# A change to a kernel

A Trainium2 kernel in raw Bass. Each change is traced through the code before it is run; then its result is given, and at the end why.

## The inputs

From the reference program:

~~~python
kernel_name = 'mk_flamingo_gated_d2_seqx_r4_d6b766'
~~~

The reference program's inputs, by name, type and shape:

~~~text
x: float32 [2, 1024, 256]
ctx_1024: float32 [2, 77, 256]
mask_BxS2_bk0: bool [2, 77]
g_xattn: float32 [2]
g_ffn: float32 [2]
L0_xattn_ln_x_g: float32 [256]
L0_xattn_ln_x_b: float32 [256]
L0_xattn_ln_l_g: float32 [256]
L0_xattn_ln_l_b: float32 [256]
L0_xattn_q_gamma: float32 [64]
L0_xattn_k_gamma: float32 [64]
L0_xattn_W_q: float32 [256, 256]
L0_xattn_W_kv: float32 [256, 512]
L0_xattn_W_out: float32 [256, 256]
L0_xattn_b_out: float32 [256]
L0_ffn_W_fc: float32 [1024, 256]
L0_ffn_W_proj: float32 [256, 1024]
L1_xattn_Wq: float32 [256, 1024]
L1_xattn_bq: float32 [1024]
L1_xattn_Wk: float32 [256, 1024]
L1_xattn_bk: float32 [1024]
L1_xattn_Wv: float32 [256, 1024]
L1_xattn_bv: float32 [1024]
L1_xattn_Wo: float32 [1024, 256]
L1_xattn_bo: float32 [256]
L1_xattn_ln_gamma: float32 [256]
L1_xattn_ln_beta: float32 [256]
L1_ffn_Wr: float32 [256, 8]
L1_ffn_br: float32 [8]
L1_ffn_ln_g: float32 [256]
L1_ffn_ln_b: float32 [256]
L1_ffn_W1: float32 [8, 256, 1024]
L1_ffn_b1: float32 [8, 1024]
L1_ffn_W2: float32 [8, 1024, 256]
L1_ffn_b2: float32 [8, 256]
~~~

## The kernel

This version passes the check below. Parts that the changes do not touch are left out, as marked.

~~~python
from contextlib import ExitStack
import numpy as np
import concourse.bass as bass
from concourse import mybir
F32 = mybir.dt.float32
F32R = mybir.dt.float32r
U8 = mybir.dt.uint8
U32 = mybir.dt.uint32
I32 = mybir.dt.int32
ALU = mybir.AluOpType
ACT = mybir.ActivationFunctionType
AX = mybir.AxisListType
ds = bass.ds
P = 128
B, S, D = 2, 1024, 256
KC = D // P
NT = B * S // P
GT = 4
GN = GT * P
NG = NT // GT
BG = NG // B
C = 77
H0, E0 = 4, 64
KEYS = S + C
KPAD = KEYS + 1
KT = S // P + 1
# ... lines 27 to 29 left out
HK = H1 * C
HC = -(-HK // P)
E = 8
ROW = D + 4
# ... lines 34 to 39 stand in the diff
def spike_edges(steps=5, beta=0.9, threshold=1.0):
    f = np.float32
# ... lines 42 to 48 left out
    for n in range(1, steps + 1):
        lo, hi = f(0), f(4)
        while np.nextafter(lo, hi) < hi:
            mid = f((lo + hi) / 2)
            lo, hi = (mid, hi) if spikes(mid) < n else (lo, mid)
# ... lines 54 to 72 left out
    def __init__(self, eng, sem, base=0):
        self.eng, self.sem, self.base, self.n = eng, sem, base, 0
# ... lines 75 to 82 left out
def layers_kernel(nc, t):
    ctx = ExitStack()
    floats = {}
    def sb(where, name, shape, dt=F32):
        floats[id(where)] = floats.get(id(where), 0) + 8 * -(-int(np.prod(shape[1:])) // 8)
        return where.enter_context(nc.sbuf_tensor(name, shape, dt))
    sem = lambda name: ctx.enter_context(nc.semaphore(name))
    PS = ctx.enter_context(nc.psum_tensor("PS", [P, 8, 512], F32))
    PSf = PS[:].rearrange("p k n -> p (k n)")
    XR = sb(ctx, "XR", [P, NT, ROW])
    X = XR[:, :, 0:D]
    ident = sb(ctx, "ident", [P, P])
    ones33 = sb(ctx, "ones33", [33, P], F32R)
# ... lines 96 to 98 left out
    minus_half = sb(ctx, "minus_half", [P, 32])
# ... lines 100 to 112 left out
    fill = sb(ctx, "fill", [P, ROW])
# ... lines 114 to 117 left out
    expert_of = sb(ctx, "expert_of", [P, SLOTS], I32)
    leg = sb(ctx, "leg", [P, KC])
# ... lines 120 to 131 stand in the diff
    lnlg = sb(att, "lnlg", [P, KC])
    lnlb = sb(att, "lnlb", [P, KC])
    lnxg = sb(att, "lnxg", [P, KC])
# ... lines 135 to 157 stand in the diff
    keysT = sb(late, "keysT", [P, FC, B, 2, C])
    vwn = sb(late, "vwn", [C, H1, D])
    Zf = Z[:].rearrange("p s d -> p (s d)")
    ctxT = Zf[:, 0:KC * B * C].rearrange("p (k b c) -> p k b c", k=KC, b=B)
    bqz = Zf[:, KC * B * C:KC * B * C + FC * 33].rearrange("p (c n) -> p c n", c=FC)
# ... lines 163 to 236 left out
    sems = lambda names: [sem(name) for name in names.split()]
    (ctx_in, wts_in, vec_in, l1_in, moe_in, fold_in, vwo_done, vwo_read, ffn_in, vw_in, cross_in, w1_in, w2_in,
# ... lines 239 to 256 stand in the diff
     lif_step, lif_done) = sems(
         "g_bn g_stats rsg_var g_rstd g_z g_zT g_zT_ready h_done relu_ready h_ready y_done lif_step "
         "lif_done")
    (c_bn, c_stats, c_var, c_rstd, c_z, c_zT, c_zT_ready, c_zT_low, c_zb, x_beta, sc_done, c_max, sc_read,
     pexp_ready, c_sum, pnorm_ready, tp_done, tp_act, pvc_done, res_ready, r_bn, r_stats, r_var, r_rstd,
     r_own, x3_ready, x3_copied, x3T_done, x3T_ready, lg_done, lg_ready, x3_stats, x3_meanvar, x3_var,
     x3_once) = sems(
# ... lines 264 to 268 left out
    (e_z, e_zT, e_zT_ready, g1_done, he_act, he_dve, heT_done, heT_act, heT_dve, e_token, e_biased, g2_done,
     oe_ready) = sems(
# ... lines 271 to 275 left out
    out_rows = [sem(f"out_rows{k}") for k in range(2)]
    VECS = 12
# ... lines 278 to 284 stand in the diff
        for g in range(NG):
            dve.wait_ge(x_in[g], 16)
            for i in range(GT * g, GT * g + GT):
                own.add(dve.bn_stats(stats[:, i, :], X[:, i, :]))
# ... lines 289 to 321 left out
        own = Count(pool, pool_own)
# ... lines 323 to 335 left out
    def normalize(dve, b, u):
# ... lines 337 to 339 left out
        for s in range(GT if u < BG else 1):
            row = X[:, b * (S // P) + GT * u + s, :] if u < BG else ctxn[:, b, :]
            at = b * (S // P) + GT * u + s if u < BG else b + NT
# ... lines 343 to 345 left out
    def dve_project(dve, b):
        item = lambda i: b * ITEMS + i
        normalize(dve, b, 0)
        for i in range(ITEMS + 2):
            p = i % 2
            if i < ITEMS:
                dve.wait_ge(sq_ready, item(i) + 1)
                dve.tensor_reduce(ssum[:, p, :], sq[:, p, :].rearrange("p (h e) -> p h e", e=E0), AX.X, ALU.add) \
                   .then_inc(ssum_ready, 1)
# ... lines 355 to 374 stand in the diff
                h = 2 * H0
                rows = PS[:, 2 + i % 3, :].rearrange("p (h e) -> p h e", e=E0)
                dve.tensor_tensor(qk2[:, p, :, :, :], rows.unsqueeze(2).to_broadcast([P, h, 2, E0]),
                                  rrms[:, p, :].unsqueeze(2).unsqueeze(3).to_broadcast([P, h, 2, E0]), ALU.mult) \
                   .then_inc(qk2_ready, 1)
            if i == 0 or i == GT:
                normalize(dve, b, 1 + i // GT)
    def act_project(act, b):
        item = lambda i: b * ITEMS + i
        def scale_rows(u):
            act.wait_ge(zT_done, UNITS * b + u + 1)
            n, g, c = (GN, lnlg, lnlb) if u < BG else (P, lnxg, lnxb)
            for k in range(KC):
                last = act.activation(lnT[:, k, 0:n], PS[:, k, 0:n], ACT.Identity, bias=c[:, k:k + 1],
                                      scale=g[:, k:k + 1])
            last.then_inc(lnT_ready, 1)
        scale_rows(0)
        for i in range(ITEMS + 2):
# ... lines 393 to 402 stand in the diff
                scale_rows(2)
            if i >= 2:
# ... lines 405 to 421 stand in the diff
                row = X[:, b * (S // P) + GT * g + s, :]
                last = pool.tensor_tensor(row, row, boutb[:], ALU.add)
            last.then_inc(bias_added, 1)
    def pe_project(pe, b):
        item = lambda i: b * ITEMS + i
        def turn_rows(u):
            pe.wait_ge(z_ready, UNITS * b + u + 1)
            if u > 0:
                pe.wait_ge(lnT_ready, UNITS * b + u)
# ... lines 431 to 433 left out
            last.then_inc(zT_done, 1)
        def qkv(i):
            s, p = i % GT, i % 2
            pe.wait_ge(lnT_ready, UNITS * b + i // GT + 1)
            if i >= 3:
                pe.wait_ge(qk2_ready, item(i) - 2)
            for k in range(KC):
                last = pe.matmul(PS[:, 2 + i % 3, :], lnT[:, k, s * P:s * P + P], wqkv[:, k, 0:2 * D],
# ... lines 442 to 448 stand in the diff
            last.then_inc(v_done, 1)
        def turn_heads(i):
            pe.wait_ge(qk2_ready, item(i) + 1)
            if i >= 1:
                pe.wait_ge(low_ready, item(i))
# ... lines 454 to 456 left out
            last.then_inc(qkT_done, 1)
        turn_rows(0)
        for i in range(ITEMS + 2):
            if i < ITEMS:
                qkv(i)
            if i == 3 or i == 7:
# ... lines 463 to 670 stand in the diff
        for k in range(KC):
            for b in range(B):
                last = pe.transpose(PS[:, k0, (k * B + b) * P:(k * B + b) * P + P], ctxn[:, b, k * P:k * P + P], ident[:])
        bank.filled(last)
        for c2 in range(0, FC, 2):
            k0 = bank.to_fill()
            for c in range(2):
                for k in range(KC):
                    at = (c * KC + k) * P
# ... lines 680 to 682 left out
        for w in (wk1, wv1):
            for c in range(FC):
                k0 = bank.to_fill()
# ... lines 686 to 705 left out
        for k in range(KC):
            for c4 in range(0, FC, 4):
                k0 = bank.to_fill()
# ... lines 709 to 711 left out
        for c2 in range(0, FC, 2):
            k0 = bank.to_fill()
            for c in range(2):
                for k in range(KC):
                    at = (c * KC + k) * P
# ... lines 717 to 720 left out
    def act_fold(act):
        vw_bank = Ring(act, vwo_done, vwo_read, VWO_BANKS)
        for b in range(B):
            if b > 0:
                act.wait_ge(vw_out[b - 1], 16)
            for h in range(H1):
                k0 = vw_bank.to_read()
# ... lines 728 to 735 stand in the diff
        bank.read(dve.tensor_copy(ctxT[:].rearrange("p k b c -> p (k b) c"),
                                  PS[:, k0, :].rearrange("p (a n) -> p a n", n=P)[:, :, 0:C]))
        for c2 in range(0, FC, 2):
            k0 = bank.to_read()
            bank.read(dve.tensor_copy(wqT[:, c2:c2 + 2, :], PS[:, k0, :].rearrange("p (c n) -> p c n", c=2)))
# ... lines 741 to 744 left out
        for c in range(FC):
            k0 = bank.to_read()
            for a in range(2):
                lo = slice(a * E0, a * E0 + E0)
# ... lines 749 to 751 left out
        for c in range(FC):
            k0 = bank.to_read()
            bank.read(dve.tensor_scalar(valsT[:, c, :, :], PS[:, k0, 0:B * C].rearrange("p (b c) -> p b c", b=B),
                                        bv1[:, c:c + 1], None, ALU.add))
        for c in range(FC):
# ... lines 757 to 763 left out
            k0 = bank.to_read()
            sums = PS[:, k0, 0:2 * B * C].rearrange("p (b n) -> p b n", b=B)
# ... lines 766 to 769 left out
        for k in range(KC):
            for c4 in range(0, FC, 4):
                k0 = bank.to_read()
                high, low = (w[:, k, c4 * P:c4 * P + 4 * P] for w in (wfcH, wfcL))
                own.add(dve.tensor_copy(high, PS[:, k0, :]))
                own.wait()
                bank.read(dve.tensor_tensor(low, PS[:, k0, :], high.bitcast(F32), ALU.subtract))
        for c2 in range(0, FC, 2):
            k0 = bank.to_read()
            bank.read(dve.tensor_copy(wprojT[:, c2:c2 + 2, :], PS[:, k0, :].rearrange("p (c n) -> p c n", c=2)))
# ... lines 780 to 786 stand in the diff
            sp.wait_ge(vwo_read, H1 * b + H1)
            rows = t["vw_rows"][b]
            sp.dma_start(rows.rearrange("(h c) n -> c h n", c=C), vwn[:]).then_inc(vw_out[b], 16)
# ... lines 790 to 924 left out
        def scores(n, b, p):
            pe.wait_ge(c_zT_low, n + 1)
            if exists(n - 1):
                pe.wait_ge(sc_read, 2 * n)
            for i, (c0, c1) in enumerate(SCORES):
                for z, w in ((zcH, kwH), (zcH, kwL), (zcL, kwH)):
                    for k in range(KC):
                        pe.matmul(PS[:, 1 + i, 0:c1 - c0], z[:, p, k * P:k * P + P], w[:, k, b, c0:c1],
                                  start=w is kwH and z is zcH and k == 0, stop=False)
                last = pe.matmul(PS[:, 1 + i, 0:c1 - c0], ones33[:], kc[:, b, c0:c1], start=False, stop=True)
                if i == 0 or i == len(SCORES) - 1:
                    last.then_inc(sc_done, 1)
        def turn_probs(n, p):
            pe.wait_ge(pnorm_ready, 2 * n + 2)
            for c, (c0, c1) in enumerate(ctx_chunks):
                ins = pe.transpose(PS[0:c1 - c0, 4 + c // 4, c % 4 * P:c % 4 * P + P], pc[:, p, c0:c1], ident[:])
            ins.then_inc(tp_done, 1)
        def values(n, b, p):
            if exists(n - 1):
                pe.wait_ge(res_ready, n)
            pe.wait_ge(tp_act, 4 * n + 4)
            for c, (c0, c1) in enumerate(ctx_chunks):
                r = c1 - c0
                ins = pe.matmul(PS[:, 7, 0:D], pcT[0:r, c, :], vw[0:r, b, c, :], start=c == 0, stop=c == HC - 1)
            ins.then_inc(pvc_done, 1)
# ... lines 950 to 1101 left out
        def numerators(n, p, part):
            h0, h1 = PARTS[part]
            act.wait_ge(sc_read, 2 * n + part + 1)
            pr = pc[:, p, h0 * C:h1 * C]
            act.activation(pr, pr, ACT.Exp).then_inc(pexp_ready, 1)
# ... lines 1107 to 1189 left out
    def pool_consts(pool):
        pool.memset(fill[:], NO_TOKEN).then_inc(const_set, 1)
        pool.memset(upper[:], 1.0).then_inc(const_set, 1)
        pool.memset(onesq[:], 1.0).then_inc(const_set, 1)
        pool.iota(iotas[:, 0, 0:E], pattern=[[1, E]], base=-E, channel_multiplier=0,
                  allow_small_or_imprecise_dtypes=True).then_inc(const_set, 1)
        pool.iota(iotas[:, 1, 0:SLOTS], pattern=[[1, SLOTS]], base=0, channel_multiplier=0,
                  allow_small_or_imprecise_dtypes=True).then_inc(const_set, 1)
        pool.iota(iotas[:, 2, 0:NT], pattern=[[P, NT]], base=0, channel_multiplier=1,
                  allow_small_or_imprecise_dtypes=True).then_inc(const_set, 1)
# ... lines 1200 to 1205 stand in the diff
            pool.dma_start(rows[:, n0:n1, :], fill[:].unsqueeze(1).to_broadcast([P, n1 - n0, ROW]))                 .then_inc(out_rows[p], 16)
    flat = lambda v: v.rearrange("p t e -> p (t e)")
    def pe_route(pe):
        pe.wait_ge(x3T_ready, NT)
        pe.wait_ge(sc_read, 2 * NT)
        pe.wait_ge(const_set, 7)
# ... lines 1212 to 1221 left out
        own = Count(dve, route_own)
# ... lines 1223 to 1281 left out
        tiles, at, step = small(1), 2, 1
# ... lines 1283 to 1485 left out
        for lo in (0, E0):
# ... lines 1487 to 1494 left out
        sp_experts(sp)
    @block.gpsimd
# ... lines 1497 to 1502 stand in the diff
                           pattern=[[-1, P]], channel_multiplier=1).then_inc(ident_set, 1)
        pool_norm(pool)
        pool_consts(pool)
        pool.wait_ge(wts_in, 64)
        pool.wait_ge(tanh_ready, 1)
        pool.tensor_scalar(wout[:], wout[:], tg[:, 0:1], None, ALU.mult).then_inc(wout_scaled, 1)
# ... lines 1509 to 1517 stand in the diff
        pool_cross(pool)
        pool_route(pool)
        pool_experts(pool)
    @block.scalar
    def _(act):
        def column(dst, name, k, done=vec_in):
            act.dma_start(dst, t[name].rearrange("(k p) -> p k", k=k),
                          allow_slow_non_contiguous=True).then_inc(done, 16)
        act.dma_start(gates[:, 0:2], t["g_xattn"].partition_broadcast(P)).then_inc(vec_in, 16)
        act.dma_start(gates[:, 2:4], t["g_ffn"].partition_broadcast(P)).then_inc(vec_in, 16)
        act.dma_start(boutb[:], t["L0_xattn_b_out"].partition_broadcast(P)).then_inc(vec_in, 16)
        column(lnlg[:], "L0_xattn_ln_l_g", KC)
        column(lnlb[:], "L0_xattn_ln_l_b", KC)
        column(lnxg[:], "L0_xattn_ln_x_g", KC)
        column(lnxb[:], "L0_xattn_ln_x_b", KC)
# ... lines 1533 to 1539 stand in the diff
        act.dma_start(b1[:], t["L1_ffn_b1"].rearrange("e (c p) -> p e c", p=P),
                      allow_slow_non_contiguous=True).then_inc(moe_in, 16)
# ... lines 1542 to 1548 stand in the diff
        act_ffn(act)
# ... lines 1550 to 1552 left out
    @block.tensor
# ... lines 1554 to 1562 stand in the diff
        pe_ffn(pe)
# ... lines 1564 to 1567 left out
    def _(dve):
# ... lines 1569 to 1577 stand in the diff
        dve.memset(ones33[32:33, :].bitcast(F32), 1.0).then_inc(ones_set, 1)
# ... lines 1579 to 1589 stand in the diff
        dve.wait_ge(tg_ready, 1)
# ... lines 1591 to 1615 left out
~~~

## The check

Each version is built for the chip and then run in the instruction-level simulator with its race detector on. The run must end, and the outputs must be finite and agree with the reference within bounds. A version can fail by a data race, a semaphore race, a deadlock, NaN or inf, wrong values, a read of memory that it has not written, or a refusal by the build. The simulator fills memory that was never written with NaN and refuses most reads of bytes that still belong to an earlier tile.

## Change 1, to the kernel above

~~~diff
--- before.py
+++ after.py
@@ -34,6 +34,8 @@
 GATE, TOKEN, MEAN, ROOT = D, D + 1, D + 2, D + 3
 SLOTS = (B * S - E) // P + E
 NO_TOKEN = 4096.0
+MASKROW = 64
+SHIFT = 96
 LN_EPS = 1e-5
 RMS_EPS = 1e-8
 MASKED = 1e30
@@ -120,12 +122,15 @@
     leb = sb(ctx, "leb", [P, KC])
     b1 = sb(ctx, "b1", [P, E, FC])
     att = ExitStack()
-    QS = sb(att, "QS", [P, BG, H0, GN], F32R)
-    KH = sb(att, "KH", [P, H0, KPAD], F32R)
-    KL = sb(att, "KL", [P, H0, KPAD], F32R)
-    VHL = sb(att, "VHL", [P, KT, H0, 2, E0], F32R)
-    prob = sb(att, "prob", [P, 2, GT, KEYS])
-    OT = sb(att, "OT", [P, 2, GN])
+    QA = sb(att, "QA", [P, BG, H0, GN], F32R)
+    QB = sb(att, "QB", [P, BG, H0, GN], F32R)
+    KA = sb(att, "KA", [P, H0, KPAD], F32R)
+    KB = sb(att, "KB", [P, H0, KPAD], F32R)
+    V = sb(att, "V", [P, KT, H0, E0])
+    NM = sb(att, "NM", [P, 2, 2, SHIFT + GT], F32R)
+    identr = sb(att, "identr", [P, P], F32R)
+    blocks = sb(att, "blocks", [P, GT, P])
+    onecol = sb(att, "onecol", [P, 1])
     wqkv = sb(att, "wqkv", [P, KC, 3 * D])
     wout = sb(att, "wout", [P, H0, D])
     boutb = sb(att, "boutb", [P, D])
@@ -135,23 +140,23 @@
     lnxb = sb(att, "lnxb", [P, KC])
     qgam = sb(att, "qgam", [P, 1])
     kgam = sb(att, "kgam", [P, 1])
-    masku = sb(att, "masku", [1, B, C], U8)
-    maskr = sb(att, "maskr", [1, B, C + 1], F32R)
+    masku = sb(att, "masku", [P, B, C], U8)
     ssum = sb(att, "ssum", [P, 2, 2 * H0])
     rms2 = sb(att, "rms2", [P, 2, 2 * H0])
     rrms = sb(att, "rrms", [P, 2, 2 * H0])
-    nmax = sb(att, "nmax", [P, 2, GT])
-    lsum = sb(att, "lsum", [P, 2, GT])
-    rl = sb(att, "rl", [P, 2, GT])
+    scratch = sb(att, "scratch", [P, 4])
+    rl = sb(att, "rl", [P, 2, 2, GT])
     proj_buffers = ExitStack()
     lnT = sb(proj_buffers, "lnT", [P, KC, GN])
     sq = sb(proj_buffers, "sq", [P, 2, 2 * D])
     qk2 = sb(proj_buffers, "qk2", [P, 2, 2 * H0, 2, E0])
     proj_buffers.close()
     att_buffers = ExitStack()
-    PB = 4
-    PH = sb(att_buffers, "PH", [P, PB, GN], F32R)
-    PL = sb(att_buffers, "PL", [P, PB, GN], F32R)
+    EB = 4
+    EX = sb(att_buffers, "EX", [P, EB, 2, GN])
+    sumP = sb(att_buffers, "sumP", [P, 2, GN])
+    sumD = sb(att_buffers, "sumD", [P, 2, GN])
+    OT = sb(att_buffers, "OT", [P, 2, GN])
     att_buffers.close()
     att.close()
     late = ExitStack()
@@ -239,18 +244,18 @@
      b2_in, scattered) = sems(
          "ctx_in wts_in vec_in l1_in moe_in fold_in vwo_done vwo_read ffn_in vw_in cross_in w1_in w2_in b2_in "
          "scattered")
-    (ident_set, zero_set, half_set, mask_set, ones_set, const_set, tanh_ready, gam_scaled,
+    (ident_set, zero_set, half_set, ones_set, const_set, tanh_ready, gam_scaled,
      wout_scaled, tg_ready, lnb_scaled, waited_pool, waited_dve, dve_own, route_own) = sems(
-         "ident_set zero_set half_set mask_set ones_set const_set tanh_ready gam_scaled "
+         "ident_set zero_set half_set ones_set const_set tanh_ready gam_scaled "
          "wout_scaled tg_ready lnb_scaled waited_pool waited_dve dve_own route_own")
-    (g_zT_low, fold_own, stats_ready, rstd_ready, pool_own, root_in, root_out, z_ready, zT_done, lnT_ready, qkv_done, v_done, v_high, v_low, sq_ready,
-     ssum_ready, rms_mean, rrms_ready, qk2_ready, qkT_done, high_ready, low_ready, bias_added) = sems(
-         "g_zT_low fold_own stats_ready rstd_ready pool_own root_in root_out z_ready zT_done lnT_ready qkv_done v_done v_high v_low sq_ready "
-         "ssum_ready rms_mean rrms_ready qk2_ready qkT_done high_ready low_ready bias_added")
-    (s_done, max_ready, exp_done, t_done, tile_high, tile_low, pv_done, ot_ready, proj_done, rl_ready,
-     proj_added) = sems(
-         "s_done max_ready exp_done t_done tile_high tile_low pv_done ot_ready proj_done rl_ready "
-         "proj_added")
+    (g_zT_low, fold_own, stats_ready, rstd_ready, pool_own, root_in, root_out, z_ready, zT_done, lnT_ready, qkv_done, v_done, v_ready, sq_ready,
+     ssum_ready, rms_mean, rrms_ready, qk2_ready, qkT_done, high_ready, low_ready, keys_ready, bias_added) = sems(
+         "g_zT_low fold_own stats_ready rstd_ready pool_own root_in root_out z_ready zT_done lnT_ready qkv_done v_done v_ready sq_ready "
+         "ssum_ready rms_mean rrms_ready qk2_ready qkT_done high_ready low_ready keys_ready bias_added")
+    (rows_set, s_done, max_ready, shift_done, shift_ready, st_done, exp_done, pv_done, pool_summed,
+     dve_summed, sum_done, rl_ready, ot_ready, proj_done, proj_added) = sems(
+         "rows_set s_done max_ready shift_done shift_ready st_done exp_done pv_done pool_summed "
+         "dve_summed sum_done rl_ready ot_ready proj_done proj_added")
     (fold_done, fold_read, zeroed, kc_high) = sems(
          "fold_done fold_read zeroed kc_high")
     (g_bn, g_stats, rsg_var, g_rstd, g_z, g_zT, g_zT_ready, h_done, relu_ready, h_ready, y_done,
@@ -278,7 +283,8 @@
     ITEMS = S // P + 1
     UNITS = BG + 1
     LAST = ITEMS - 1
-    MP = BG * H0
+    PAIRS0 = BG * H0 // 2
+    PP = PAIRS0 * B
     key_rows = lambda j: P if j < KT - 1 else C
     def dve_norm(dve):
         own = Count(dve, dve_own)
@@ -355,20 +361,17 @@
                 dve.wait_ge(ssum_ready, item(i) + 1)
                 dve.tensor_scalar(rms2[:, p, :], ssum[:, p, :], 1.0 / E0, RMS_EPS ** 2, ALU.mult, ALU.max) \
                    .then_inc(rms_mean, 1)
-                dve.wait_ge(v_high, item(i) + 1)
-                v = PS[:, 5, 0:D].rearrange("p (h e) -> p h e", h=H0)
-                dve.tensor_tensor(VHL[:, i, :, 1, :], v, VHL[:, i, :, 0, :].bitcast(F32), ALU.subtract).then_inc(v_low, 1)
             if i >= 2:
                 j, s = i - 2, (i - 2) % GT
                 dve.wait_ge(high_ready, item(j) + 1)
                 if j < LAST:
-                    low = QS[E0:P, j // GT, :, s * P:s * P + P]
-                    dve.scalar_tensor_tensor(low, PS[E0:P, 6, :].rearrange("p (h n) -> p h n", h=H0), qgam[E0:P, :],
+                    low = QB[0:E0, j // GT, :, s * P:s * P + P]
+                    dve.scalar_tensor_tensor(low, PS[0:E0, 6, :].rearrange("p (h n) -> p h n", h=H0), qgam[0:E0, :],
                                              low.bitcast(F32), ALU.mult, ALU.subtract)
                 w = P if j < LAST else C + 1
-                cols = slice(j * P, j * P + w)
-                dve.scalar_tensor_tensor(KL[:, :, cols], PS[:, 7, :].rearrange("p (h n) -> p h n", h=H0)[:, :, 0:w],
-                                         kgam[:, :], KH[:, :, cols].bitcast(F32), ALU.mult, ALU.subtract) \
+                low = KB[E0:P, :, j * P:j * P + w]
+                dve.scalar_tensor_tensor(low, PS[E0:P, 7, :].rearrange("p (h n) -> p h n", h=H0)[:, :, 0:w],
+                                         kgam[E0:P, :], low.bitcast(F32), ALU.mult, ALU.subtract) \
                    .then_inc(low_ready, 1)
             if i < ITEMS:
                 dve.wait_ge(rrms_ready, item(i) + 1)
@@ -393,10 +396,12 @@
             p = i % 2
             if i < ITEMS:
                 act.wait_ge(qkv_done, item(i) + 1)
+                if i >= 2:
+                    act.wait_ge(ssum_ready, item(i) - 1)
                 act.activation(sq[:, p, :], PS[:, 2 + i % 3, :], ACT.Square).then_inc(sq_ready, 1)
                 act.wait_ge(v_done, item(i) + 1)
-                act.activation(VHL[:, i, :, 0, :], PS[:, 5, 0:D].rearrange("p (h e) -> p h e", h=H0), ACT.Copy) \
-                   .then_inc(v_high, 1)
+                act.activation(V[:, i, :, :], PS[:, 5, 0:D].rearrange("p (h e) -> p h e", h=H0), ACT.Copy) \
+                   .then_inc(v_ready, 1)
             if i == 3:
                 scale_rows(1)
             if i == 7:
@@ -405,17 +410,24 @@
                 j, s = i - 2, (i - 2) % GT
                 act.wait_ge(qkT_done, item(j) + 1)
                 if j < LAST:
-                    act.activation(QS[:, j // GT, :, s * P:s * P + P], PS[:, 6, :].rearrange("p (h n) -> p h n", h=H0),
-                                   ACT.Copy, scale=qgam[:, :])
+                    queries = PS[:, 6, :].rearrange("p (h n) -> p h n", h=H0)
+                    act.activation(QB[:, j // GT, :, s * P:s * P + P], queries, ACT.Copy, scale=qgam[:, :])
+                    act.activation(QA[0:E0, j // GT, :, s * P:s * P + P], queries[0:E0], ACT.Copy, scale=qgam[0:E0, :])
                 w = P if j < LAST else C + 1
-                act.activation(KH[:, :, j * P:j * P + w],
+                act.activation(KB[:, :, j * P:j * P + w],
                                PS[:, 7, :].rearrange("p (h n) -> p h n", h=H0)[:, :, 0:w],
                                ACT.Copy, scale=kgam[:, :]).then_inc(high_ready, 1)
     def pool_project(pool, b):
-        for i in range(ITEMS):
+        for i in range(ITEMS + 2):
             p = i % 2
-            pool.wait_ge(rms_mean, b * ITEMS + i + 1)
-            pool.tensor_tensor(rrms[:, p, :], rms2[:, p, :], minus_half[:, 0:2 * H0], ALU.pow).then_inc(rrms_ready, 1)
+            if i < ITEMS:
+                pool.wait_ge(rms_mean, b * ITEMS + i + 1)
+                pool.tensor_tensor(rrms[:, p, :], rms2[:, p, :], minus_half[:, 0:2 * H0], ALU.pow).then_inc(rrms_ready, 1)
+            if i >= 2:
+                j = i - 2
+                w = P if j < LAST else C + 1
+                pool.wait_ge(high_ready, b * ITEMS + j + 1)
+                pool.tensor_copy(KA[0:E0, :, j * P:j * P + w], KB[0:E0, :, j * P:j * P + w].bitcast(F32)).then_inc(keys_ready, 1)
         for g in range(BG):
             wait_apart(pool, z_ready, UNITS * b + g + 1, waited_pool)
             for s in range(GT):
@@ -442,7 +454,7 @@
                                  start=k == 0, stop=k == KC - 1)
             last.then_inc(qkv_done, 1)
             if i >= 1:
-                pe.wait_ge(v_low, item(i))
+                pe.wait_ge(v_ready, item(i))
             for k in range(KC):
                 last = pe.matmul(PS[:, 5, 0:D], lnT[:, k, s * P:s * P + P], wqkv[:, k, 2 * D:3 * D],
                                  start=k == 0, stop=k == KC - 1)
@@ -463,208 +475,216 @@
                 turn_rows(1 + i // GT)
             if i >= 2:
                 turn_heads(i - 2)
-    SCORES_AT = (0, 5 * 512 - KPAD)
-    KEY_CHUNKS = []
-    for at in SCORES_AT:
-        cuts = [at] + [c for c in range(512, 5 * 512, 512) if at < c < at + KPAD] + [at + KPAD]
-        KEY_CHUNKS.append([(c0 // 512, c0 % 512, c0 - at, c1 - at) for c0, c1 in zip(cuts, cuts[1:])])
-    SHARED = 2
-    TURNS = []
-    for m in range(MP):
-        order = [0, 1, 2, "out 0", 3, 4, 5, "out 1", 6, 7, 8]
-        TURNS += [(m, x) if isinstance(x, int) else (m - 1, x) for x in order if isinstance(x, int) or m > 0]
-    TURNS += [(MP - 1, "out 0"), (MP - 1, "out 1")]
-    bank_of = lambda m, x: 5 + TURNS.index((m, x)) % 2
+    CHUNKS = ((0, 512), (512, 1024), (1024, KPAD))
+    MAX_AT, ST_AT, PV_AT, OUT_AT = 0, 3, 5, 6
+    SHIFT_AT, SUM_AT = 128, 384
+    POOL_CHUNKS = 6
+    CHUNK_OF_STEP = {1: (0,), 3: (1, 2), 5: (3, 4), 7: (5, 6), 8: (7, 8)}
+    heads_of = lambda j: (2 * (j % 2), 2 * (j % 2) + 1)
+    pool_read = lambda n, c: (POOL_CHUNKS - 1) * n + max(c, 1)
+    dve_read = lambda n, c: 3 * n + (1 if c < KT - 1 else 2)
     def pe_attend(pe, b):
-        def wait_bank(m, x):
-            at = TURNS.index((m, x))
-            if at >= 2:
-                m0, x0 = TURNS[at - 2]
-                if isinstance(x0, int):
-                    pe.wait_ge(tile_low, KT * (MP * b + m0) + x0 + 1)
-                else:
-                    pe.wait_ge(proj_added, GT * (MP * b + m0) + (2 if x0 == "out 0" else 4))
-        def scores(m, s, shared):
-            g, h, p = m // H0, m % H0, s % 2
-            at = GT * m + s
-            if at >= 2:
-                pe.wait_ge(exp_done, GT * MP * b + at - 1)
-            else:
-                pe.wait_ge(low_ready, ITEMS * b + ITEMS)
-                pe.wait_ge(v_low, ITEMS * b + ITEMS)
-            q = QS[:, g, h, s * P:s * P + P]
-            for bank, c, k0, k1 in KEY_CHUNKS[p]:
-                if (bank == SHARED) == shared:
-                    masked = k1 == KPAD
-                    for k in (KH, KL):
-                        last = pe.matmul(PS[:, bank, c:c + k1 - k0], q, k[:, h, k0:k1], start=k is KH,
-                                         stop=k is KL and not masked)
-                    if masked:
-                        c += S - k0
-                        last = pe.matmul(PS[:, bank, c:c + C + 1], ones33[0:1, :], maskr[0:1, b, :], start=False, stop=True)
-            return last
-        def own_scores(m, s):
-            scores(m, s, False)
-        def shared_scores(m, pair):
-            if GT * m + 2 * pair >= 2:
-                pe.wait_ge(exp_done, GT * MP * b + GT * m + 2 * pair)
-            scores(m, 2 * pair, True)
-            scores(m, 2 * pair + 1, True).then_inc(s_done, 1)
-        def project_out(m, half):
-            n, h, x = MP * b + m, m % H0, f"out {half}"
-            wait_bank(m, x)
+        n0 = PAIRS0 * b
+        def row_scores(j, t, at):
+            n, g, h, s = n0 + j, j // 2, heads_of(j)[t // GT], t % GT
+            for k0, k1 in CHUNKS:
+                last = pe.matmul(PS[:, at + k0 // 512, 0:k1 - k0], QA[0:MASKROW + 1, g, h, s * P:s * P + P],
+                                 KA[0:MASKROW + 1, h, k0:k1], start=True, stop=True)
+            last.then_inc(s_done, 1)
+        def turn_shift(j, i):
+            n = n0 + j
+            pe.wait_ge(max_ready, 2 * GT * n + GT * i + GT)
+            pe.matmul(PS[0:SHIFT + GT, MAX_AT + 2, SHIFT_AT + i * P:SHIFT_AT + i * P + P], NM[:, n % 2, i, :], identr[:],
+                      start=True, stop=True).then_inc(shift_done, 1)
+        def key_scores(j, c):
+            n, g, r = n0 + j, j // 2, key_rows(c)
+            for i, h in enumerate(heads_of(j)):
+                if c == 0:
+                    pe.wait_ge(shift_ready, 2 * n + i + 1)
+                if n > n0 or c > 0:
+                    pe.wait_ge(exp_done, 2 * (KT * n + c) - 1 + i)
+                out, cols = PS[0:r, ST_AT + i, :], slice(c * P, c * P + r)
+                pe.matmul(out, KA[0:SHIFT + GT, h, cols], QA[0:SHIFT + GT, g, h, :], start=True, stop=False)
+                pe.matmul(out, KB[:, h, cols], QB[:, g, h, :], start=False, stop=True).then_inc(st_done, 1)
+        def values(j, c):
+            n, r = n0 + j, key_rows(c)
+            if c == 0 and n > 0:
+                pe.wait_ge(ot_ready, n)
+            pe.wait_ge(exp_done, 2 * (KT * n + c) + 2)
+            for i, h in enumerate(heads_of(j)):
+                last = pe.matmul(PS[i * E0:i * E0 + E0, PV_AT, :], V[0:r, c, h, :], EX[0:r, (KT * n + c) % EB, i, :],
+                                 start=c == 0, stop=c == KT - 1)
+            last.then_inc(pv_done, 1)
+        def sums(j):
+            n = n0 + j
+            pe.wait_ge(dve_summed, 3 * n + 3)
+            if n > 0:
+                pe.wait_ge(rl_ready, n)
+            for i in range(2):
+                for s in range(GT):
+                    last = pe.matmul(PS[:, MAX_AT + 2, SUM_AT + i * GT + s:SUM_AT + i * GT + s + 1],
+                                     sumD[:, i, s * P:s * P + P], onecol[:], start=True, stop=True)
+            last.then_inc(sum_done, 1)
+        def project_out(j, half):
+            n = n0 + j
             if half == 0:
                 pe.wait_ge(ot_ready, n + 1)
-                pe.wait_ge(wout_scaled, 1)
+                if n > 0:
+                    pe.wait_ge(proj_added, 2 * GT * n)
+            else:
+                pe.wait_ge(proj_added, 2 * GT * n + GT)
             for s in (2 * half, 2 * half + 1):
-                last = pe.matmul(PS[:, bank_of(m, x), s % 2 * D:s % 2 * D + D], OT[:, m % 2, s * P:s * P + P],
-                                 wout[:, h, :], start=True, stop=True)
+                for i, h in enumerate(heads_of(j)):
+                    lo = slice(i * E0, i * E0 + E0)
+                    last = pe.matmul(PS[:, OUT_AT + i, s % 2 * D:s % 2 * D + D], OT[lo, n % 2, s * P:s * P + P],
+                                     wout[lo, h, :], start=True, stop=True)
             last.then_inc(proj_done, 1)
-        def turn_probs(m, j):
-            n = MP * b + m
-            wait_bank(m, j)
-            for s in range(GT):
-                if j == 0:
-                    pe.wait_ge(exp_done, GT * n + s + 1)
-                last = pe.transpose(PS[0:key_rows(j), bank_of(m, j), s * P:s * P + P],
-                                    prob[:, m % 2, s, j * P:j * P + key_rows(j)], ident[:])
-            last.then_inc(t_done, 1)
-        def values(m, j):
-            n, h, r = MP * b + m, m % H0, key_rows(j)
-            if j == 0 and m > 0:
-                pe.wait_ge(ot_ready, n)
-            at = (KT * m + j) % PB
-            pe.wait_ge(tile_low, KT * n + j + 1)
-            v = VHL[0:r, j, h, :, :].rearrange("p a e -> p (a e)")
-            pe.matmul(PS[:, 7, :], v, PH[0:r, at, :], start=j == 0, stop=False)
-            pe.matmul(PS[:, 7, :], v, PL[0:r, at, :], start=False, stop=j == KT - 1).then_inc(pv_done, 1)
-        for pair in range(2):
-            own_scores(0, 2 * pair)
-            own_scores(0, 2 * pair + 1)
-            shared_scores(0, pair)
-        for m in range(MP):
-            own = (lambda s: own_scores(m + 1, s)) if m + 1 < MP else (lambda s: None)
-            shared = (lambda pair: shared_scores(m + 1, pair)) if m + 1 < MP else (lambda pair: None)
-            out = (lambda half: project_out(m - 1, half)) if m > 0 else (lambda half: None)
-            own(0)
-            turn_probs(m, 0)
-            turn_probs(m, 1)
-            own(1)
-            shared(0)
-            if m > 0:
-                values(m - 1, 7)
-                values(m - 1, 8)
-            turn_probs(m, 2)
-            values(m, 0)
-            out(0)
-            values(m, 1)
-            turn_probs(m, 3)
-            own(2)
-            turn_probs(m, 4)
-            own(3)
-            shared(1)
-            values(m, 2)
-            turn_probs(m, 5)
-            values(m, 3)
-            out(1)
-            turn_probs(m, 6)
-            values(m, 4)
-            turn_probs(m, 7)
-            values(m, 5)
-            turn_probs(m, 8)
-            values(m, 6)
-        values(MP - 1, KT - 2)
-        values(MP - 1, KT - 1)
-        for half in range(2):
-            project_out(MP - 1, half)
+        pe.wait_ge(high_ready, ITEMS * b + ITEMS)
+        pe.wait_ge(keys_ready, ITEMS * b + ITEMS)
+        pe.wait_ge(rows_set, 8 + b + 1)
+        for t in range(2 * GT):
+            if t >= 2:
+                pe.wait_ge(max_ready, 2 * GT * n0 + t - 1)
+            row_scores(0, t, MAX_AT if t % 2 == 0 else ST_AT)
+            if t == GT + 1:
+                turn_shift(0, 0)
+        turn_shift(0, 1)
+        pe.wait_ge(low_ready, ITEMS * b + ITEMS)
+        pe.wait_ge(v_ready, ITEMS * b + ITEMS)
+        for j in range(PAIRS0):
+            for c in range(KT):
+                key_scores(j, c)
+                if j + 1 < PAIRS0:
+                    if c < 2 * GT:
+                        pe.wait_ge(max_ready, 2 * GT * (n0 + j + 1) + c)
+                        row_scores(j + 1, c, MAX_AT)
+                    if c == 5:
+                        turn_shift(j + 1, 0)
+                    if c == KT - 1:
+                        turn_shift(j + 1, 1)
+                if j > 0:
+                    if c == 2:
+                        sums(j - 1)
+                        project_out(j - 1, 0)
+                    if c == 4:
+                        project_out(j - 1, 1)
+                for done in CHUNK_OF_STEP.get(c, ()):
+                    values(j, done)
+        sums(PAIRS0 - 1)
+        project_out(PAIRS0 - 1, 0)
+        project_out(PAIRS0 - 1, 1)
     def dve_attend(dve, b):
-        def row_max(m, s):
-            at = SCORES_AT[s % 2]
-            dve.wait_ge(s_done, 2 * (MP * b + m) + s // 2 + 1)
-            dve.tensor_reduce(nmax[:, m % 2, s:s + 1], PSf[:, at:at + KEYS], AX.X, ALU.max, negate=True) \
-               .then_inc(max_ready, 1)
-        def low_part(m, j):
-            n, r, at = MP * b + m, key_rows(j), (KT * m + j) % PB
-            dve.wait_ge(tile_high, KT * n + j + 1)
-            dve.tensor_tensor(PL[0:r, at, :], PS[0:r, bank_of(m, j), :], PH[0:r, at, :].bitcast(F32), ALU.subtract) \
-               .then_inc(tile_low, 1)
-        def reciprocals(m):
-            dve.wait_ge(exp_done, GT * (MP * b + m) + GT)
-            dve.reciprocal(rl[:, m % 2, :], lsum[:, m % 2, :]).then_inc(rl_ready, 1)
-        def add_out(m, half):
-            n, g = MP * b + m, m // H0
+        n0 = PAIRS0 * b
+        def row_max(j, t, at):
+            n = n0 + j
+            dve.wait_ge(s_done, 2 * GT * n + t + 1)
+            dve.tensor_reduce(NM[:, n % 2, t // GT, SHIFT + t % GT:SHIFT + t % GT + 1], PSf[:, 512 * at:512 * at + KEYS],
+                              AX.X, ALU.max, negate=True).then_inc(max_ready, 1)
+        def keep_shift(j, i):
+            n, g, h = n0 + j, j // 2, heads_of(j)[i]
+            dve.wait_ge(shift_done, 2 * n + i + 1)
+            turned = PS[SHIFT:SHIFT + GT, MAX_AT + 2, SHIFT_AT + i * P:SHIFT_AT + i * P + P]
+            dve.tensor_tensor(QA[SHIFT:SHIFT + GT, g, h, :].rearrange("p (s n) -> p s n", s=GT),
+                              turned.unsqueeze(1).to_broadcast([GT, GT, P]), blocks[SHIFT:SHIFT + GT, :, :],
+                              ALU.mult).then_inc(shift_ready, 1)
+        def sum_first(j):
+            n = n0 + j
+            dve.wait_ge(exp_done, 2 * (KT * n + KT - 2) + 2)
+            if n > 0:
+                dve.wait_ge(sum_done, n)
+            at = [(KT * n + c) % EB for c in (POOL_CHUNKS, POOL_CHUNKS + 1)]
+            dve.tensor_tensor(sumD[:], EX[:, at[0], :, :], EX[:, at[1], :, :], ALU.add).then_inc(dve_summed, 1)
+        def sum_rest(j):
+            n = n0 + j
+            dve.wait_ge(exp_done, 2 * (KT * n + KT - 1) + 2)
+            dve.wait_ge(dve_summed, 3 * n + 1)
+            dve.tensor_tensor(sumD[0:C], sumD[0:C], EX[0:C, (KT * n + KT - 1) % EB, :, :], ALU.add).then_inc(dve_summed, 1)
+            dve.wait_ge(pool_summed, pool_read(n, POOL_CHUNKS - 1))
+            dve.wait_ge(dve_summed, 3 * n + 2)
+            dve.tensor_tensor(sumD[:], sumD[:], sumP[:], ALU.add).then_inc(dve_summed, 1)
+        def reciprocals(j):
+            n = n0 + j
+            dve.wait_ge(sum_done, n + 1)
+            dve.reciprocal(rl[:, n % 2].rearrange("p i s -> p (i s)"),
+                           PS[:, MAX_AT + 2, SUM_AT:SUM_AT + 2 * GT]).then_inc(rl_ready, 1)
+        def add_out(j, half):
+            n, g = n0 + j, j // 2
             dve.wait_ge(proj_done, 2 * n + half + 1)
             if half == 0:
                 dve.wait_ge(rl_ready, n + 1)
-            for s in (2 * half, 2 * half + 1):
-                if m % H0 == 0:
-                    dve.wait_ge(bias_added, BG * b + g + 1)
+                dve.wait_ge(bias_added, BG * b + g + 1)
+            for i in range(2):
+                for s in (2 * half, 2 * half + 1):
+                    done = 2 * GT * n + GT * half + 2 * i + s % 2
+                    if done >= 2:
+                        dve.wait_ge(proj_added, done - 1)
+                    row = X[:, b * (S // P) + GT * g + s, :]
+                    dve.scalar_tensor_tensor(row, PS[:, OUT_AT + i, s % 2 * D:s % 2 * D + D], rl[:, n % 2, i, s:s + 1],
+                                             row, ALU.mult, ALU.add).then_inc(proj_added, 1)
+        for t in range(2 * GT):
+            row_max(0, t, MAX_AT if t % 2 == 0 else ST_AT)
+            if t == GT + 1:
+                keep_shift(0, 0)
+        keep_shift(0, 1)
+        for j in range(PAIRS0):
+            for c in range(KT):
+                if j + 1 < PAIRS0 and c < 2 * GT:
+                    row_max(j + 1, c, MAX_AT)
+                if j + 1 < PAIRS0 and c == 5:
+                    keep_shift(j + 1, 0)
+                if j > 0 and c == 2:
+                    reciprocals(j - 1)
+                    add_out(j - 1, 0)
+                if j > 0 and c == 4:
+                    add_out(j - 1, 1)
+                if c == KT - 2:
+                    sum_first(j)
+                if j + 1 < PAIRS0 and c == KT - 1:
+                    keep_shift(j + 1, 1)
+            sum_rest(j)
+        reciprocals(PAIRS0 - 1)
+        add_out(PAIRS0 - 1, 0)
+        add_out(PAIRS0 - 1, 1)
+    def pool_attend(pool, b):
+        for j in range(PAIRS0):
+            n = PAIRS0 * b + j
+            if n > 0:
+                pool.wait_ge(dve_summed, 3 * n)
+            for c in range(1, POOL_CHUNKS):
+                pool.wait_ge(exp_done, 2 * (KT * n + c) + 2)
+                before = EX[:, KT * n % EB, :, :] if c == 1 else sumP[:]
+                if c > 1:
+                    pool.wait_ge(pool_summed, pool_read(n, c - 1))
+                pool.tensor_tensor(sumP[:], before, EX[:, (KT * n + c) % EB, :, :], ALU.add).then_inc(pool_summed, 1)
+    def act_attend(act, b):
+        n0 = PAIRS0 * b
+        def numerators(j, c):
+            n, r = n0 + j, key_rows(c)
+            k = KT * n + c
+            if k >= EB:
+                m, d = divmod(k - EB, KT)
+                act.wait_ge(pv_done, k - EB + 1)
+                if d < POOL_CHUNKS:
+                    act.wait_ge(pool_summed, pool_read(m, d))
                 else:
-                    dve.wait_ge(proj_added, GT * n - GT + s + 1)
-                row = X[:, b * (S // P) + GT * g + s, :]
-                dve.scalar_tensor_tensor(row, PS[:, bank_of(m, f"out {half}"), s % 2 * D:s % 2 * D + D],
-                                         rl[:, m % 2, s:s + 1], row, ALU.mult, ALU.add).then_inc(proj_added, 1)
-        for s in range(GT):
-            row_max(0, s)
-        for m in range(MP):
-            nxt = (lambda s: row_max(m + 1, s)) if m + 1 < MP else (lambda s: None)
-            out = (lambda half: add_out(m - 1, half)) if m > 0 else (lambda half: None)
-            low_part(m, 0)
-            low_part(m, 1)
-            nxt(0)
-            nxt(1)
-            low_part(m, 2)
-            out(0)
-            low_part(m, 3)
-            low_part(m, 4)
-            nxt(2)
-            nxt(3)
-            low_part(m, 5)
-            out(1)
-            low_part(m, 6)
-            reciprocals(m)
-            low_part(m, 7)
-            low_part(m, 8)
-        for half in range(2):
-            add_out(MP - 1, half)
-    def act_attend(act, b):
-        def exps(m, s):
-            at = SCORES_AT[s % 2]
-            act.wait_ge(max_ready, GT * (MP * b + m) + s - s % 2 + 2)
-            act.activation(prob[:, m % 2, s, :], PSf[:, at:at + KEYS], ACT.Exp,
-                           bias=nmax[:, m % 2, s:s + 1], accum_out=lsum[:, m % 2, s:s + 1]).then_inc(exp_done, 1)
-        def high_part(m, j):
-            n, r, at = MP * b + m, key_rows(j), (KT * m + j) % PB
-            act.wait_ge(t_done, KT * n + j + 1)
-            act.wait_ge(pv_done, KT * n + j + 1)
-            act.activation(PH[0:r, at, :], PS[0:r, bank_of(m, j), :], ACT.Copy).then_inc(tile_high, 1)
-        def copy_out(m):
-            act.wait_ge(pv_done, KT * (MP * b + m) + KT + PB)
-            act.activation(OT[:, m % 2, :], PS[:, 7, :], ACT.Copy).then_inc(ot_ready, 1)
-        for s in range(GT):
-            exps(0, s)
-        for m in range(MP):
-            nxt = (lambda s: exps(m + 1, s)) if m + 1 < MP else (lambda s: None)
-            high_part(m, 0)
-            high_part(m, 1)
-            if m > 0:
-                copy_out(m - 1)
-            high_part(m, 2)
-            nxt(0)
-            nxt(1)
-            high_part(m, 3)
-            high_part(m, 4)
-            high_part(m, 5)
-            nxt(2)
-            high_part(m, 6)
-            nxt(3)
-            high_part(m, 7)
-            high_part(m, 8)
-        copy_out(MP - 1)
+                    act.wait_ge(dve_summed, dve_read(m, d))
+            for i in range(2):
+                act.wait_ge(st_done, 2 * k + i + 1)
+                act.activation(EX[0:r, k % EB, i, :], PS[0:r, ST_AT + i, :], ACT.Exp).then_inc(exp_done, 1)
+        def copy_out(j):
+            n = n0 + j
+            act.wait_ge(pv_done, KT * n + KT)
+            act.activation(OT[:, n % 2, :], PS[:, PV_AT, :], ACT.Copy).then_inc(ot_ready, 1)
+        for j in range(PAIRS0):
+            for c in range(KT):
+                numerators(j, c)
+                if j > 0 and c == 0:
+                    copy_out(j - 1)
+        copy_out(PAIRS0 - 1)
     ctx_chunks = [(c0, min(c0 + P, HK)) for c0 in range(0, HK, P)]
     def pe_fold(pe):
         bank, vw_bank = Ring(pe, fold_done, fold_read, FOLD_BANKS), Ring(pe, vwo_done, vwo_read, VWO_BANKS)
-        pe.wait_ge(proj_added, GT * MP * B)
+        pe.wait_ge(proj_added, 2 * GT * PP)
         pe.wait_ge(ctx_in, 16)
         pe.wait_ge(fold_in, 16 * 4)
         k0 = bank.to_fill()
@@ -728,8 +748,7 @@
                 vw_bank.read(act.activation(vwn[:, h, :], PS[0:C, k0, 0:D], ACT.Copy))
     def dve_fold(dve):
         bank, own = Ring(dve, fold_done, fold_read, FOLD_BANKS), Count(dve, fold_own)
-        dve.wait_ge(proj_added, GT * MP * B)
-        dve.wait_ge(pv_done, KT * MP * B + PB)
+        dve.wait_ge(proj_added, 2 * GT * PP)
         dve.wait_ge(l1_in, 48)
         dve.memset(bqz[:], 0.0).then_inc(zeroed, 1)
         k0 = bank.to_read()
@@ -780,7 +799,7 @@
     FOLD_BANKS, VWO_BANKS = [0, 1, 2, 3, 4], [5, 6, 7]
     FOLD_ALL = 1 + FC // 2 + 2 * FC + 3 * FC + FC
     def sp_fold(sp):
-        sp.wait_ge(proj_added, GT * MP * B)
+        sp.wait_ge(proj_added, 2 * GT * PP)
         sp.dma_start(wfc, t["L0_ffn_W_fc"].rearrange("(c p) d -> p c d", p=P)).then_inc(ffn_in, 16)
         sp.dma_start(wproj, t["L0_ffn_W_proj"].rearrange("(k p) f -> p k f", p=P)).then_inc(ffn_in, 16)
         for b in range(B):
@@ -1200,6 +1219,11 @@
         pool.wait_ge(const_set, 6)
         pool.affine_select(out=upper[:], in_=upper[:], compare_op=ALU.is_gt, fill=0.0, base=0,
                            pattern=[[1, P]], channel_multiplier=-1).then_inc(const_set, 1)
+    def pool_rows(pool):
+        pool.wait_ge(rows_set, 4)
+        pool.affine_select(out=blocks[:], in_=blocks[:], compare_op=ALU.not_equal, fill=1.0, base=-SHIFT,
+                           pattern=[[-1, GT], [0, P]], channel_multiplier=1).then_inc(rows_set, 1)
+        pool.tensor_copy(identr[:], ident[:]).then_inc(rows_set, 1)
     def pool_fill(pool):
         rows = t["sorted"].rearrange("(n p) r -> p n r", p=P)
         for p, (n0, n1) in enumerate(((0, SLOTS // 2), (SLOTS // 2, SLOTS))):
@@ -1497,6 +1521,11 @@
     def _(pool):
         pool.memset(ctxn[:], 0.0).then_inc(zero_set, 1)
         pool.memset(ident[:], 0.0).then_inc(ident_set, 1)
+        pool.memset(QA[:].bitcast(F32), 0.0).then_inc(rows_set, 1)
+        pool.memset(KA[:].bitcast(F32), 0.0).then_inc(rows_set, 1)
+        pool.memset(NM[:].bitcast(F32), 0.0).then_inc(rows_set, 1)
+        pool.memset(blocks[:], 0.0).then_inc(rows_set, 1)
+        pool.memset(onecol[:], 1.0)
         pool.memset(minus_half[:], -0.5).then_inc(half_set, 1)
         pool.wait_ge(ident_set, 1)
         pool.affine_select(out=ident[:], in_=ident[:], compare_op=ALU.not_equal, fill=1.0, base=0,
@@ -1509,9 +1538,11 @@
         pool.tensor_scalar(boutb[:], boutb[:], tg[:, 0:1], None, ALU.mult).then_inc(wout_scaled, 1)
         pool.tensor_scalar(tg5[:], tg[:, 2:3], 0.2, None, ALU.mult).then_inc(tg_ready, 1)
         pool.wait_ge(wout_scaled, 2)
-        with pool.Fori(0, B) as b:
+        pool_rows(pool)
+        for b in range(B):
             pool_project(pool, b)
-        pool.wait_ge(proj_added, GT * MP * B)
+            pool_attend(pool, b)
+        pool.wait_ge(proj_added, 2 * GT * PP)
         pool.memset(keysT[:].rearrange("p c b a n -> p (c b a n)"), 0.0).then_inc(zeroed, 1)
         pool_fill(pool)
         pool_ffn(pool)
@@ -1533,7 +1564,7 @@
         for lo in (0, E0):
             column(qgam[lo:lo + E0, :], "L0_xattn_q_gamma", 1)
             column(kgam[lo:lo + E0, :], "L0_xattn_k_gamma", 1)
-        act.dma_start(masku[:], t["mask_BxS2_bk0"].rearrange("(a b) c -> a b c", a=1)).then_inc(vec_in, 16)
+        act.dma_start(masku[MASKROW:MASKROW + 1], t["mask_BxS2_bk0"].rearrange("(a b) c -> a b c", a=1)).then_inc(vec_in, 16)
         for done, dst, name, k in ((l1_in, bq1[:], "L1_xattn_bq", FC), (l1_in, bk1[:], "L1_xattn_bk", FC), (l1_in, bv1[:], "L1_xattn_bv", FC),
                                    (moe_in, leg[:], "L1_ffn_ln_g", KC), (moe_in, leb[:], "L1_ffn_ln_b", KC)):
             column(dst, name, k, done)
@@ -1542,7 +1573,7 @@
         act.wait_ge(vec_in, 16 * VECS)
         act.activation(tg[:], gates[:], ACT.Tanh).then_inc(tanh_ready, 1)
         act.wait_ge(gam_scaled, 1)
-        with act.Fori(0, B) as b:
+        for b in range(B):
             act_project(act, b)
             act_attend(act, b)
         act_fold(act)
@@ -1554,9 +1585,8 @@
     def _(pe):
         pe.wait_ge(ident_set, 2)
         pe.wait_ge(wts_in, 64)
-        pe.wait_ge(mask_set, 2)
         pe.wait_ge(ones_set, 3)
-        with pe.Fori(0, B) as b:
+        for b in range(B):
             pe_project(pe, b)
             pe_attend(pe, b)
         pe_fold(pe)
@@ -1569,9 +1599,9 @@
         dve_norm(dve)
         dve.wait_ge(vec_in, 16 * VECS)
         dve.tensor_scalar(qgam[:], qgam[:], E0 ** -0.5, None, ALU.mult).then_inc(gam_scaled, 1)
-        dve.memset(maskr[:].bitcast(F32), 0.0).then_inc(mask_set, 1)
-        dve.wait_ge(mask_set, 1)
-        dve.tensor_scalar(maskr[:, :, 0:C], masku[:], 1.0, MASKED, ALU.subtract, ALU.mult).then_inc(mask_set, 1)
+        dve.wait_ge(rows_set, 4)
+        dve.memset(QA[MASKROW:MASKROW + 1].bitcast(F32), 1.0).then_inc(rows_set, 1)
+        dve.memset(KA[SHIFT:SHIFT + GT].bitcast(F32), 1.0).then_inc(rows_set, 1)
         dve.memset(ones33[:].bitcast(F32), 0.0).then_inc(ones_set, 1)
         dve.wait_ge(ones_set, 1)
         dve.memset(ones33[0:1, :].bitcast(F32), 1.0).then_inc(ones_set, 1)
@@ -1579,11 +1609,13 @@
         dve.memset(rsg[:, 0:1], 0.0).then_inc(lif_done, 2)
         dve.memset(rsg[:, 1:2], 0.0).then_inc(y_done, 1)
         dve.memset(rsg[:, 2:3], 0.0).then_inc(oe_ready, 4)
-        dve.memset(nmax[:, 0, 0:1], 0.0).then_inc(pv_done, PB)
-        dve.memset(nmax[:, 0, 1:2], 0.0).then_inc(lg_ready, 1)
-        dve.memset(nmax[:, 0, 2:3], 0.0).then_inc(x3_stats, 1)
-        dve.memset(nmax[:, 0, 3:4], 0.0).then_inc(x3_var, 4)
-        with dve.Fori(0, B) as b:
+        dve.memset(scratch[:, 1:2], 0.0).then_inc(lg_ready, 1)
+        dve.memset(scratch[:, 2:3], 0.0).then_inc(x3_stats, 1)
+        dve.memset(scratch[:, 3:4], 0.0).then_inc(x3_var, 4)
+        for b in range(B):
+            dve.tensor_scalar(KA[MASKROW:MASKROW + 1, :, S:S + C],
+                              masku[MASKROW:MASKROW + 1, b, :].unsqueeze(1).to_broadcast([1, H0, C]), 1.0, MASKED,
+                              ALU.subtract, ALU.mult).then_inc(rows_set, 1)
             dve_project(dve, b)
             dve_attend(dve, b)
         dve_fold(dve)
~~~

### Trace

1. Hunks in order.
- Constants: MASKROW 64, SHIFT 96.
- Buffers: QA, QB, KA, KB, NM, identr, blocks and onecol replace QS, KH, KL, prob and maskr. VHL becomes V. EX, sumP, sumD and OT sit in `att_buffers`, over lnT, sq and qk2.
- Semaphores: mask_set goes; rows_set, keys_ready, v_ready, shift_*, st_done, *_summed and sum_done come.
- Projection: ACT writes QB, QA[0:64] and KB; DVE writes lows into QB[0:64] and KB[64:128]; Pool copies KA[0:64].
- Attention: banks 0-2 maxima, with shift and sums also in bank 2; 3-4 scores, 5 values, 6-7 output.
- Fold waits become `2 * GT * PP`; set-up memsets are added; `Fori` becomes Python `range`.

2. Space. Per partition, QA/QB add 4096 floats over QS, V saves 2304, prob frees 8808 and OT frees 1024 outside the overlay. The overlay maximum rises from 5120 to 7168. The total shrinks.

3. Does rows_set 9 name all writers? Pool gives four memset increments, DVE two, `pool_rows` two, and the batch-0 mask write one: nine. The batch-1 increment follows `dve_attend(dve, 0)`, which needs PE past its wait for 9. Both waits for 4 can only be met after Pool's four, since DVE increments after its own wait. ACT's first QA write follows qkT_done, behind PE's `ident_set, 2`, and that increment comes after Pool's QA memset. onecol has no increment, but later Pool work does; each Q7 core finishes its share before starting the next, so completion of the later instruction covers it.

4. Algebra. QA rows 0-63 are Q high, row 64 is 1, rows 96-99 are shifts. KA rows 0-63 are K high, row 64 the mask, rows 96-99 are 1, the rest zero. QB/KB add Q low times K high and Q high times K low. `blocks` is 1 where p - 96 equals s, so column block s receives only its own negative maximum. Only low times low is dropped; an inexact maximum cancels in the division. Values hold.

5. In-place lows. high_ready is on ACT's last KB write. DVE then changes KB[64:128], while Pool reads KB[0:64]: disjoint. PE waits for high_ready and keys_ready before row scores and low_ready before key scores. Every operand pair starts in one quadrant (0, 64 or 96). Closed.

6. EX ring, EB = 4. For k = 4, ACT waits pv_done 1 and pool_summed 1, chunk 0's readers. For k = 10, the old chunk is 6: pv_done 7 and dve_summed 1. For k = 12, chunk 8: dve_summed 2. Is there a cycle? values(0) is issued at step 1, 1-2 at step 3, 3-4 at step 5, 5-6 at step 7. key_scores at step 8 needs exp 7, which needs values 3, issued at step 5. No cycle. sumP waits `dve_summed, 3 * n`; sumD waits `sum_done, n`.

7. Overlay and batch change. lnT, sq and qk2 for batch 1 are written only after PE's batch-1 projection work, behind every PE read of EX, sumD and OT; the last sums had waited for all three dve_summed. Late buffers wait proj_added 64. Closed.

8. Output counts. `done = 2 * GT * n + GT * half + 2 * i + s % 2`. For n = 0, half 0, i = 1, s = 0, done is 2 and the wait is 1, covering the earlier add to that row. Half 1 waits `2 * GT * n + GT`, so banks 6 and 7 are drained before being rewritten. The two row tiles use separate banks. Closed.

9. Bank 2 at start-up. Even t uses `MAX_AT`: its third chunk writes bank 2, columns 0-77. At t = 4, PE writes banks 0-2 and raises s_done; DVE `row_max(0, 4, 0)` reads `PSf[:, 0:1101]`, bank 2 included. At t = 5 PE waits only max_ready 4, meaning t = 0..3 are finished, writes banks 3-5, then issues `turn_shift(0, 0)`, whose wait is `2 * GT * n + GT` = 4. That matmul writes `PS[0:SHIFT + GT, MAX_AT + 2, SHIFT_AT ...]`: bank 2, columns 128-255, partitions 0-99. Does anything order it after row_max of t = 4? That would require max_ready 5, and no wait there asks for it.

10. Steady state, j = 0, c = 5. PE waits max_ready 8 + 5 = 13, issues `row_scores(1, 5, MAX_AT)`, then `turn_shift(1, 0)` waiting 12, already met. DVE starts row_max(1, 5) on s_done, which waits for nothing that PE does afterwards. So PE writes bank 2 while DVE may read bank 2 on the same partitions. Next, at c = 6 PE waits max_ready 14, which row_max 5 meets; DVE then runs `keep_shift(1, 0)` on bank 2, partitions 96-99, while `row_scores(1, 6, MAX_AT)` writes bank 2. Nothing makes PE wait for shift_ready there.

11. Sums. At j = 1, c = 2 PE issues row_scores(2, 2), then sums(0) into bank 2 columns 384-391; its waits, dve_summed 3 (and rl_ready only for n > 0), say nothing of row_max(2, 2). DVE then reads these sums in `reciprocals(0)` while PE, waiting only for max_ready 16 + 3, writes row_scores(2, 3) into bank 2. Same pattern.

12. Are disjoint bytes enough? The Trainium skill's PSUM page says any two different engines on one bank and 32-partition quadrant collide whatever the columns, and that guards go by bank and quadrant. The removed code guarded exactly this: its two score tiles used disjoint columns of bank 2, yet `shared_scores` waited for both previous exps, and ACT waited for both maxima. Those waits go and no equivalent comes. Correctness of the bytes themselves survives: shift, sums and scores never share columns, and each of those matmuls is a complete start/stop group.

13. Remaining places: ST banks 3 and 4 are each guarded by exp_done, and bank 5 by ot_ready. An odd stationary width, KA[0:100] by 77 columns, is a build question the Trainium skill does not settle.

14. Weighing: arithmetic, counts, slots and space close. The open fault is bank 2: PE shift, sum and score writes against DVE reads with no order, first at t = 5 of batch 0. The forecast is a PSUM bank conflict, reported as a data race. The remaining doubt is whether the detector judges by bank or by bytes.

Verdict before the run: it fails with a data race (chance of passing: 36 in 100).

### Result

The version failed with a data race.

~~~text
PsumBankConflict: PSUM bank conflict (core 0): DVE READ(PS) and the earlier PE WRITE(PS) both use PSUM bank 2, partitions 0-31, and nothing orders them: the earlier instruction is PE instruction #141 and engine DVE is only synchronized with PE instructions through #137.
Prior Instruction I-2546 :  PE Matmult wait:S[max_ready]>=4 out=[dt.float32@PS_set+1152:[[4096, 100], [1, 128]]] in=[dt.float32r@identr_set:[[128, 128], [1, 128]], dt.float32r@NM_set:[[400, 128], [1, 100]]] start_tensor_calc=True stop_tensor_calc=True tile_size=(128, 128) tile_position=(0, 0)  update:S[shift_done]++1
Current Instruction I-6148 : DVE TensorReduce wait:S[s_done]>=5 out=[dt.float32r@NM_set+196:[[400, 128], [1, 1]]] in=[dt.float32@PS_set:[[4096, 128], [1, 1101]]] op=AluOpType.max axis=AxisListType.X negate=True  update:S[max_ready]++1
~~~

## Trying a fix

Step 9 found this fault: the PE write at `PS_set+1152`, columns 128-255 of bank 2, waits `max_ready>=4`, while the DVE `TensorReduce` waiting `s_done>=5` reads 1101 columns from `PS_set`. Steps 10 and 11 name the repeats; each needs the missing wait on PE.

~~~diff
--- before.py
+++ after.py
@@ -488,4 +488,8 @@
         def row_scores(j, t, at):
             n, g, h, s = n0 + j, j // 2, heads_of(j)[t // GT], t % GT
+            if t == GT + 2:
+                pe.wait_ge(shift_ready, 2 * n + 1)
+            if t == 3 and j > 1:
+                pe.wait_ge(rl_ready, n - 1)
             for k0, k1 in CHUNKS:
                 last = pe.matmul(PS[:, at + k0 // 512, 0:k1 - k0], QA[0:MASKROW + 1, g, h, s * P:s * P + P],
@@ -494,5 +498,5 @@
         def turn_shift(j, i):
             n = n0 + j
-            pe.wait_ge(max_ready, 2 * GT * n + GT * i + GT)
+            pe.wait_ge(max_ready, 2 * GT * n + GT + 2 * i + 2)
             pe.matmul(PS[0:SHIFT + GT, MAX_AT + 2, SHIFT_AT + i * P:SHIFT_AT + i * P + P], NM[:, n % 2, i, :], identr[:],
                       start=True, stop=True).then_inc(shift_done, 1)
@@ -519,4 +523,6 @@
             n = n0 + j
             pe.wait_ge(dve_summed, 3 * n + 3)
+            if j + 2 < PAIRS0:
+                pe.wait_ge(max_ready, 2 * GT * (n + 2) + 3)
             if n > 0:
                 pe.wait_ge(rl_ready, n)
~~~

The shifts wait for 6 and 8 maxima, row 6 for `keep_shift`, the sums for row 2's maximum, and row 3 for `reciprocals`. `key_scores` already guards the second shift. DVE reaches each awaited increment using only work that PE issued earlier, so no cycle appears. No space changes. The main risk is a second fault that the first stop hid, in the overlay, the `onecol` memset or left-out lines. Chance of passing: 80 in 100.

The patched version passed the check.

The pass bears out the cause and the added waits as a group; no hunk was tested alone, and the patched version was not run on a chip. The patch cures the fault by ordering both directions. It gives up some overlap of PE with DVE on bank 2. The first shift at start-up waits for six maxima where five would do, since the sixth is read from banks 3-5. No further place to mend shows in the printed lines.

## Why change 1 failed

The deciding rule is from the Trainium skill's PSUM page: two engines may not access one bank and 32-partition quadrant together, even at different columns. Before the change, `shared_scores` waited for the earlier exps, which followed the maxima, before PE wrote bank 2 again. The same page measures a TensorE write against a VectorE read there as PSUM_COLLISION when the streams overlap, with mostly wrong read data, so a chip would be exposed too.

The trace in hindsight. The trace's forecast was right. Step 9 decided it, and step 12 supplied the rule.

Step 2 is false at "rises from 5120 to 7168": lnT 1024, sq 1024 and qk2 2048 make 4096, and PH plus PL are also 4096. The total still shrinks.

Step 13 is false at "ST banks 3 and 4 are each guarded by exp_done": for chunk 0 of batch 0's and batch 1's first pair the exp_done wait is skipped, and the max_ready wait of `turn_shift(0, 1)`, which asks for all eight maxima, orders it behind DVE's reads. Its clause on bank 5 is incomplete too: `values` skips ot_ready at n = 0, and the odd-t row scores also use bank 5, which that same max_ready wait covers.

Step 14's doubt is settled: the detector judges by bank and quadrant. The races of steps 10 and 11 were not reported, since the run stopped earlier; the patched version keeps shifts and sums in bank 2 and orders them there. The build accepted the operand doubted in step 13.

To carry over. When a change parks a small matmul result in the spare columns of a PSUM bank that another engine still reads, check that the matmul's wait counts that reader's completion, by bank and quadrant rather than by columns, and that the bank's next writer waits for the result to be read.
